# A change to a kernel

A Trainium2 kernel in raw Bass. Each change is traced through the code before it is run; then its result is given, and at the end why.

## The inputs

From the reference program:

~~~python
kernel_name = 'mk_flamingo_gated_d4_seqx_r8_6b1b33'
~~~

The reference program's inputs, by name, type and shape:

~~~text
x: float32 [4, 256, 256]
ctx_2048: float32 [4, 512, 256]
mask_BxS2_ik0: int32 [4, 512]
mask_BxS2_bk0: bool [4, 512]
g_xattn: float32 [4]
g_ffn: float32 [4]
L0_xattn_Wq: float32 [256, 256]
L0_xattn_bq: float32 [256]
L0_xattn_Wk: float32 [256, 256]
L0_xattn_bk: float32 [256]
L0_xattn_Wv: float32 [256, 256]
L0_xattn_bv: float32 [256]
L0_xattn_Wo: float32 [256, 256]
L0_xattn_bo: float32 [256]
L0_xattn_ln_gamma: float32 [256]
L0_xattn_ln_beta: float32 [256]
L0_xattn_residual_scale: float32 []
L0_ffn_gate_w: float32 [8, 256]
L0_ffn_w_gate: float32 [8, 256, 176]
L0_ffn_w_up: float32 [8, 256, 176]
L0_ffn_w_down: float32 [8, 176, 256]
L0_ffn_shgate_w: float32 [256]
L0_ffn_shw_gate: float32 [256, 352]
L0_ffn_shw_up: float32 [256, 352]
L0_ffn_shw_down: float32 [352, 256]
L1_ffn_router_w: float32 [256, 8]
L1_ffn_shared_gate: float32 [256, 256]
L1_ffn_shared_up: float32 [256, 256]
L1_ffn_shared_down: float32 [256, 256]
L1_ffn_w_gate: float32 [8, 256, 128]
L1_ffn_w_up: float32 [8, 256, 128]
L1_ffn_w_down: float32 [8, 128, 256]
L2_xattn_wq: float32 [256, 256]
L2_xattn_bq: float32 [256]
L2_xattn_wkv: float32 [512, 256]
L2_xattn_bkv: float32 [512]
L2_xattn_wp: float32 [256, 256]
L2_xattn_bp: float32 [256]
L2_ffn_up_weight: float32 [1024, 256]
L2_ffn_down_weight: float32 [256, 1024]
L2_ffn_up_scale: float32 [1024]
L2_ffn_down_scale: float32 [256]
L2_ffn_output_scale: float32 [1]
L3_xattn_context_lens: int32 [1]
L3_xattn_Wq: float32 [256, 256]
L3_xattn_bq: float32 [256]
L3_xattn_gq: float32 [256]
L3_xattn_Wk: float32 [256, 256]
L3_xattn_bk: float32 [256]
L3_xattn_gk: float32 [256]
L3_xattn_Wv: float32 [256, 256]
L3_xattn_bv: float32 [256]
L3_xattn_Wk_img: float32 [256, 256]
L3_xattn_bk_img: float32 [256]
L3_xattn_gk_img: float32 [256]
L3_xattn_Wv_img: float32 [256, 256]
L3_xattn_bv_img: float32 [256]
L3_xattn_Wo: float32 [256, 256]
L3_xattn_bo: float32 [256]
L3_ffn_gate_w: float32 [16, 256]
L3_ffn_w1: float32 [16, 352, 256]
L3_ffn_w2: float32 [16, 256, 176]
L3_ffn_shared_w1: float32 [704, 256]
L3_ffn_shared_w2: float32 [256, 352]
~~~

## The kernel

This version passes the check below. Parts that the changes do not touch are left out, as marked.

~~~python
from contextlib import ExitStack
import numpy as np
import concourse.bass as bass
from concourse import mybir
F32 = mybir.dt.float32
F32R = mybir.dt.float32r
I32 = mybir.dt.int32
U8 = mybir.dt.uint8
ACT = mybir.ActivationFunctionType
ALU = mybir.AluOpType
AX = mybir.AxisListType
P = 128
D = 256
KC = D // P
B = 4
S = 256
M = 512
T = B * S // P
QT = S // P
KT = M // P
NH = 16
HD = D // NH
NP = NH // 2
G = NH // 4
VW = HD + 1
IMG = 257
HALF = 512
SCALE = 1.0 / HD ** 0.5
EXP50P = float(np.exp(np.float64(50.0)))
EXP50N = float(np.exp(np.float64(-50.0)))
FAR = -float(2.0 ** 100)
MAGIC = 12582912.0
LN_EPS = 1e-5
RMS_EPS = 1e-6
FFN = [dict(E=8, K=2, H=176, HS=352), dict(E=8, K=2, H=128, HS=256), None,
       dict(E=16, K=6, H=176, HS=352)]
UNITS = [f["E"] * f["H"] + f["HS"] if f else 1024 for f in FFN]
TILES = [-(-u // P) for u in UNITS]
ROUTED = [0, 1, 3]
BG, BU, BS, BD, BW = 0, D, 2 * D, 2 * D + P, 3 * D + P
SU, SD, SS, SW = 0, D, 2 * D, 2 * D + 1
WQ, WK, WV, WO, WKI, WVI = range(6)
MATS = {0: 4, 2: 2, 3: 6}
BIAS = {(0, WQ): 0, (0, WK): 1, (0, WV): 2, (0, WO): 3, (2, WK): 4, (2, WV): 5,
        (3, WQ): 6, (3, WK): 7, (3, WV): 8, (3, WO): 9, (3, WKI): 10, (3, WVI): 11}
NB = len(BIAS) // 2
R3_KI, R3_K, R3_Q, R3_MIX = range(4)
ACC_DONE = {2: 2 * T, 3: 3 * T}
UNITS_OF_BATCH = 2 * NH
PARTS = 2 * G
def stage_steps(s, peak):
    a, r, d = s < B, peak and 1 <= s <= B, s >= 2
    plan = [(a, ("kv", s, 0)), (a, ("xt", s)), (r, ("neg", s - 1)), (a, ("kv", s, 1)), (a, ("kn", s, 0)),
            (a, ("st", s, 0)), (r, ("re", s - 1)), (d, ("dt", s - 2, 0)), (a, ("tk", s, 0)),
            (d, ("dt", s - 2, 1)), (a, ("kn", s, 1)), (a, ("st", s, 1)), (a, ("q", s)), (a, ("tk", s, 1)),
            (a, ("kn", s, 4)), (a, ("kn", s, 5)), (a, ("st", s, 4)), (a, ("st", s, 5)),
            (a, ("kv", s, 2)), (d, ("ot", s - 2)), (a, ("tq", s)), (a, ("kn", s, 2)), (a, ("st", s, 2)),
            (a, ("kv", s, 3)), (a, ("tk", s, 2)), (d, ("wo", s - 2)), (a, ("kn", s, 3)), (a, ("st", s, 3)),
            (s + 1 < B, ("ln", s + 1)), (a, ("tk", s, 3))]
    return [st for there, st in plan if there]
COST = {"kv": 2.0, "xt": 0.8, "neg": 0.5, "re": 3.5, "kn": 0.3, "st": 0.6, "tk": 1.7, "q": 1.5, "dt": 1.0,
        "ot": 0.8, "tq": 3.5, "ln": 0.8, "wo": 1.2, "mx": 1.25}
def head_steps(c):
    steps = []
    for u in range(UNITS_OF_BATCH):
        steps.append(("sc", c, u))
        if u % 4 == 2 and u >= 4:
            steps.append(("wg", c, u // 4 - 1))
        if u % 8 == 3 and u >= 8:
            steps.append(("ev", c, u // 8 - 1))
    return steps + [("wg", c, PARTS - 1), ("ev", c, G - 1)]
def order(peak):
    steps = [("ln", 0)]
    for s in range(B + 2):
        stage = stage_steps(s, peak)
        if peak and s < B:
            stage += [("mx", s, h) for h in range(NH)]
        heads = head_steps(s - 1) if 0 <= s - 1 < B else []
        lead = 0
        if heads:
            lead = stage.index(("re", s - 1)) + 1 if peak else 0
        steps += stage[:lead]
        whole = sum(COST[st[0]] for st in stage[lead:])
        so_far, n = 0.0, 0
        for st in stage[lead:]:
            steps.append(st)
            so_far += COST[st[0]]
            upto = min(len(heads), int(len(heads) * so_far / whole))
            steps += heads[n:upto]
            n = upto
        steps += heads[n:]
    return steps
def uses(st):
    if st[0] == "tk":
        return [("k", st[1], st[2], h) for h in range(2)]
    return [(st[0], st[1], qt, h) for qt in range(QT) for h in range(2)]
def rings(blk, peak):
    turn, exchange = {}, {}
    for st in order(peak):
        if st[0] in ("tk", "tq", "re"):
            for n, u in enumerate(uses(st)):
                ring = exchange if n % 2 else turn
                ring[u] = len(ring)
        elif st[0] == "dt":
            for part in range(2 if blk == 3 else 1):
                exchange[("dt", st[1], st[2], part)] = len(exchange)
        elif st[0] in ("xt", "ot", "wo"):
            exchange[st] = len(exchange)
    return turn, exchange
PROJ = {0: 0, 1: 1, 4: 2, 5: 3, 2: 4, 3: 5}
PROJ_USE = {0: 0, 1: 1, 4: 2, 5: 2, 2: 3, 3: 4}
PROJ_BANKS = (5, 2, 3)
def flamingo(nc, a, out):
    first = -(-nc.sbuf_base // 64) * 64
    top = [0]
    def at(name, offset, shape, dt=F32):
        return nc.alloc_sbuf_tensor_at(name, shape, dt, offset=first + offset)
    def size(shape, dt=F32):
        return int(np.prod(shape[1:])) * (1 if dt == U8 else 4)
    def sb(name, shape, dt=F32):
        offset = top[0]
        top[0] += -(-size(shape, dt) // 32) * 32
        assert first + top[0] <= nc.sbuf_usable_end, name
        return at(name, offset, shape, dt)
    def region(nbytes):
        offset = top[0]
        top[0] += nbytes
        return offset
    x = sb("x", [P, T, D])
    ctx_hi = sb("ctx_hi", [P, KC, B * M], F32R)
    ctx_lo = sb("ctx_lo", [P, KC, B * M], F32R)
    KREG = region(32768)
    kst = [at(f"keys{i}", KREG + i * 16384, [P, NP, M], F32R) for i in range(2)]
    ff_xh = at("ff_xh", KREG, [P, KC, B * S], F32R)
    ff_xl = at("ff_xl", KREG + 8192, [P, KC, B * S], F32R)
    ff_xn = at("ff_xn", KREG + 16384, [P, T, D])
    cn_raw = at("cn_raw", KREG + 24576, [P, 2, KT, D])
    mask_u8 = at("mask_u8", KREG, [P, B, M], U8)
    mask_row = at("mask_row", KREG + 2048, [P, M], F32R)
    QREG = region(32768)
    qst = [at(f"queries{i}", QREG + i * 16384, [P, 2, NP, S], F32R) for i in range(2)]
    ff_s = at("ff_s", QREG, [P, 2, HALF])
    ff_h = at("ff_h", QREG + 4096, [P, 2, HALF])
    ff_hh = at("ff_hh", QREG + 8192, [P, 2, HALF], F32R)
    ff_hl = at("ff_hl", QREG + 12288, [P, 2, HALF], F32R)
    cn_hi = at("cn_hi", QREG, [P, 2, KT, D], F32R)
    cn_lo = at("cn_lo", QREG + 8192, [P, 2, KT, D], F32R)
    VS = NH * VW + 16
    values = sb("values", [P, 2, 5, VS])
    PREG = region(24576)
    probs = at("probs", PREG, [P, 3, 4, 2 * S])
    ff_raw = at("ff_raw", PREG, [P, 2, BW])
    ff_wh = at("ff_wh", PREG + 2 * BW * 4, [P, 2, BW], F32R)
    ff_wl = at("ff_wl", PREG + 4 * BW * 4, [P, 2, 3 * D], F32R)
    pn = at("pn", KREG + 8192, [P, 2, M])
    pt_hi = at("pt_hi", KREG + 12288, [P, 2, KT, P], F32R)
    pt_lo = at("pt_lo", KREG + 16384, [P, 2, KT, P], F32R)
    ct_raw = at("ct_raw", PREG, [P, B, KC, M])
    bias_raw = at("bias_raw", PREG + 16384, [P, NB, D])
    w_hi = sb("w_hi", [P, 6, KC, D], F32R)
    WL = region(12288)
    w_lo = at("w_lo", WL, [P, 6, KC, D], F32R)
    w_raw = at("w_raw", WL, [P, 6, KC, D])
    w2_nat = at("w2_nat", WL + 4 * 2048, [P, 2, KC, D])
    w2_spread = at("w2_spread", WL, [P, 2, D])
    SREG = region(12288)
    stk = at("stack_k", SREG, [P, NH, 64], F32R)
    stq = at("stack_q", SREG + 4096, [P, 2, NH, 64], F32R)
    combine_t = at("combine_t", SREG, [P, B * S], F32R)
    rt = SREG + 4096
    rt_l = at("rt_l", rt, [P, T, 16])
    rt_w = at("rt_w", rt + 512, [P, T, 24])
    rt_o = at("rt_o", rt + 1280, [P, T, 24])
    rt_8 = at("rt_8", rt + 2048, [P, T, 8])
    rt_s = at("rt_s", rt + 2304, [P, 4, T])
    rt_c = at("rt_c", rt + 2432, [P, T, 18])
    gate_raw = at("gate_raw", rt + 3008, [P, KC, 16])
    gate_hi = at("gate_hi", rt + 3136, [P, KC, 16], F32R)
    gate_lo = at("gate_lo", rt + 3264, [P, KC, 16], F32R)
    o_t = sb("o_t", [P, G, 2 * S])
    kn = sb("kn", [P, 2, D])
    bias = sb("bias", [P, NB, D], F32R)
    rows = sb("rows", [P, 4, D])
    xn = sb("xn", [P, QT, D])
    xt_hi = sb("xt_hi", [P, KC, S], F32R)
    xt_lo = sb("xt_lo", [P, KC, S], F32R)
    o_n = sb("o_n", [P, QT, D])
    ot_hi, ot_lo = xt_hi, xt_lo
    o_tmp = sb("o_tmp", [P, D])
    consts = sb("consts", [P, 12])
    is_img, text_at, not_img = (consts[:, 4 * i:4 * i + 4] for i in range(3))
    ones = sb("ones", [P, 2 * P], F32R)
    zeros = ones[:, P:2 * P]
    ident_r = sb("ident_r", [P, P], F32R)
    ident = ident_r[:, :].bitcast(F32)
    ident_raw = at("ident_raw", KREG, [P, P])
    w2_diag = at("w2_diag", KREG + 4096, [P, 4, P])
    negmax = sb("negmax", [P, 2, QT, NH, 2])
    g_all = sb("g_all", [P, 8])
    stat = sb("stat", [P, 8, 6])
    mv = sb("mv", [P, T, 2])
    ve = sb("ve", [P, T])
    rstd = sb("rstd", [P, T])
    half_neg = sb("half_neg", [P, T])
    rms = sb("rms", [P, 3, 6])
    small = sb("small", [P, 64])
    aug0 = sb("aug0", [P, B * KT])
    aug3 = sb("aug3", [P, KT, 5])
    keep3 = sb("keep3", [P, KT])
    mask_i = sb("mask_i", [P, B * KT], I32)
    lens_i = sb("lens_i", [P, 1], I32)
    fscale = sb("fscale", [P, 2])
    scal = sb("scal", [P, 3])
    res_scale = scal[:, 0:1]
    psum_cm = nc.psum_tensor("psum", [P, 8, 512], F32)
    ctx = ExitStack()
    psum = ctx.enter_context(psum_cm)
    sems = {}
    def sem(name):
        if name not in sems:
            sems[name] = ctx.enter_context(nc.semaphore(name))
        return sems[name]
    def attention_events(kind, blk):
        peak = blk != 0
        turn, exchange = rings(blk, peak)
        return {"xn_done": B, "b_full": len(exchange), "b_done": len(exchange), "b_hi": 0 if blk == 2 else 2 * B,
                "pj_full": 5 * B, "kq_hi": 6 * B, "kq_st": 6 * B, "v_done": KT * B,
                "t_full": len(turn), "t_act": len(turn),
                "st_full": UNITS_OF_BATCH * B, "p_exp": UNITS_OF_BATCH * B, "p_done": 0 if peak else PARTS * B,
                "mx_full": QT * NH * B if peak else 0, "mx_done": QT * NH * B if peak else 0,
                "neg_done": B if peak else 0, "o_full": PARTS * B, "o_done": G * B,
                "on_done": QT * B if peak else 0, "ss_done": 6 * B if blk == 3 else 0,
                "kn_done": {0: 0, 2: 2 * B, 3: 6 * B}[blk],
                "pw": {0: 2 * B, 2: B, 3: 7 * B}[blk]}[kind]
    counted = {}
    def before_attention(kind, blk):
        if (kind, blk) not in counted:
            counted[kind, blk] = sum(attention_events(kind, g) for g in (0, 2, 3) if g < blk)
        return counted[kind, blk]
    ATTENTION_EVENTS = (
        "xn_done b_full b_hi b_done pj_full kq_hi kq_st ss_done kn_done v_done t_full t_act "
        "st_full p_exp p_done mx_full mx_done o_full o_done neg_done on_done pw_in pw_out").split()
    FF_EVENTS = (
        "f_xn f_xt f_hi f_lo f_rt f_cb f_ct f_cth f_ctd f_pin f_pout f_gf f_sd f_uf f_td f_cf f_hm f_hh "
        "f_hr f_dd f_w1h f_w1r f_w2h f_w2r f_acc f_gh f_gl f_re f_ree").split()
    MEMORY_EVENTS = ("c_xn c_xt c_hi c_lo c_cnh c_cnl c_sf c_mx c_pn c_tf c_th c_tl c_pv c_x c_pin c_pout "
                     "c_mr q_int q_t q_tc q_diag q_sp").split()
    LOADS = ([f"d_x{b}" for b in range(B)] + [f"d_ct{b}" for b in range(B)] + [f"d_w0{m}" for m in range(4)] +
             [f"d_w3{m}" for m in range(6)] +
             ("d_small d_bias d_w2 d_w2n d_rows0 d_rows2 d_rows3 d_rows3a d_gate d_mask1 d_down d_ff0 d_ff1 "
              "d_cn0 d_cn1 d_out").split())
    START = ("v_init ct_l0 ones_done beta_used bp_used z_done g_tanh ct_h ct_l w0_h w0_l bias_h bias_l w2_l "
             "w3_l aug_done").split()
    CHAINS = ["dve", "pool"]
    for name in ATTENTION_EVENTS + FF_EVENTS + MEMORY_EVENTS + LOADS + START + CHAINS:
        sem(name)
    chain = {"dve": 0, "pool": 0}
    def wait(eng, kind, n):
        if isinstance(n, int) and n <= 0:
            return
        eng.wait_ge(sems[kind], n)
    def link(eng, name, ins):
        chain[name] += 1
        ins.then_inc(sems[name], 1)
        eng.wait_ge(sems[name], chain[name])
    def then(ins, kind):
        ins.then_inc(sems[kind], 1)
    def passes(eng, dst, lhs, rhs, start=True, stop=True, groups=KC):
        pairs = [(i, j) for i in range(len(lhs)) for j in range(len(rhs)) if i + j < 2]
        n = 0
        for k in range(groups):
            for i, j in pairs:
                last = eng.matmul(dst, lhs[i](k), rhs[j](k), start=start and n == 0,
                                  stop=stop and n == groups * len(pairs) - 1, skip_group_check=True)
                n += 1
        return last
    def attention(blk):
        peak = blk != 0
        steps = order(peak)
        turn, exchange = rings(blk, peak)
        hi_steps = [e for e in sorted(exchange, key=exchange.get)
                    if e[0] == "xt" or e[0] == "ot"]
        two = blk == 3
        def w(eng, kind, n):
            if n > 0:
                eng.wait_ge(sems[kind], n + before_attention("pw" if kind[:2] == "pw" else kind, blk))
        def proj(b, i):
            return 6 * b + PROJ[i]
        def through_kn(i):
            return blk == 3 or (blk == 2 and i >= 4)
        def place(b, i):
            bank = PROJ_BANKS[(5 * b + PROJ_USE[i]) % 3]
            half = D if i == 5 else 0
            return psum[:, bank, half:half + D]
        def full(b, i):
            return 5 * b + PROJ_USE[i] + 1
        def wait_proj_free(eng, b, i):
            if peak and b:
                w(eng, "mx_done", QT * NH * b)
            use = 5 * b + PROJ_USE[i] - 3
# ... lines 301 to 310 left out
        def kn_count(b, i):
            return proj(b, i) + 1 if blk == 3 else 2 * b + (i - 4) + 1
        def parts(mat):
            p = [lambda c: w_hi[:, mat, c, :], lambda c: w_lo[:, mat, c, :]]
            return p[:1] if blk == 2 and mat in (WQ, WO) else p
        def add_bias(eng, dst, mat, m=P, stop=True):
            i = BIAS[(blk, mat)]
            s = i // NB * 64
            return eng.matmul(dst, ones[s:s + 64, 0:m], bias[s:s + 64, i % NB, :], start=False,
                              stop=stop, skip_group_check=True)
        def xslice(hi, lo, q):
            return [lambda c: hi[:, c, q * P:(q + 1) * P], lambda c: lo[:, c, q * P:(q + 1) * P]]
        def ctx_cols(b, lo_, hi_):
            return [lambda c: ctx_hi[:, c, b * M + lo_:b * M + hi_],
                    lambda c: ctx_lo[:, c, b * M + lo_:b * M + hi_]]
        def src_of(b, i):
            n = proj(b, i)
            return kn[:, n % 2, :] if through_kn(i) else place(b, i)
        def stack_of(i):
            return stk[:, :, :] if i < 4 else stq[:, i - 4]
        def put_turned(eng, copy, u, src, kind):
            pairs, cols = slice(4 * u[3], 4 * u[3] + 4), slice(u[2] * P, (u[2] + 1) * P)
            src = src.rearrange("p (j c) -> p j c", c=P)
            if u[0] == "k":
                ins = copy(eng, kst[u[1] % 2][:, pairs, cols], src)
            else:
                for half in range(2):
                    rows_ = slice(64 * half, 64 * half + 64)
                    ins = copy(eng, qst[u[1] % 2][rows_, half, pairs, cols], src[rows_])
            then(ins, kind)
        def pe(eng):
            def project(mats, dst, mm_lhs):
                for mat, m in mats:
                    last = passes(eng, dst[0:m], mm_lhs(m), parts(mat), stop=False)
                    if (blk, mat) in BIAS:
                        last = add_bias(eng, dst[0:m], mat, m)
                return last
            def kv(b, kt):
                if b == 0 and kt == 0:
                    if blk == 0:
# ... lines 351 to 369 left out
                then(project(mats[WV], psum[:, bank, D:2 * D], lhs), "pj_full")
            def xt(st):
                b = st[1]
                w(eng, "xn_done", b + 1)
                w(eng, "b_done", exchange[st])
                for c in range(KC):
                    for qt in range(QT):
                        last = eng.transpose(psum[:, 7, c * S + qt * P:c * S + (qt + 1) * P],
                                             xn[:, qt, c * P:(c + 1) * P], ident)
                then(last, "b_full")
            def q(b):
                if blk == 0 and b == 0:
                    eng.wait_ge(sems["w0_l"], 3)
                if blk == 2 and b == 0:
                    eng.wait_ge(sems["q_tc"], 2)
                w(eng, "b_done", exchange[("xt", b)] + 1)
                wait_proj_free(eng, b, 4)
                for qt in range(QT):
# ... lines 388 to 392 left out
            def turn_stacks(st):
                if st[0] == "tk":
                    w(eng, "kq_st", proj(st[1], st[2]) + 1)
                elif st[0] == "tq":
                    w(eng, "kq_st", proj(st[1], 5) + 1)
                else:
                    w(eng, "neg_done", st[1] + 1)
                for n, use in enumerate(uses(st)):
# ... lines 401 to 411 left out
                    then(last, "b_full" if n % 2 else "t_full")
            def dt(b, qt):
                w(eng, "o_done", G * (b + 1))
                for part in range(2 if two else 1):
                    w(eng, "b_done", exchange[("dt", b, qt, part)])
                    for g in range(G):
                        last = eng.transpose(psum[:, 7, g * P:(g + 1) * P],
                                             o_t[:, g, part * S + qt * P:part * S + (qt + 1) * P], ident)
                    then(last, "b_full")
            def ot(st):
                w(eng, "b_done", exchange[st])
                if peak:
                    w(eng, "on_done", QT * (st[1] + 1))
                for c in range(KC):
                    for qt in range(QT):
                        last = eng.transpose(psum[:, 7, c * S + qt * P:c * S + (qt + 1) * P],
                                             o_n[:, qt, c * P:(c + 1) * P], ident)
                then(last, "b_full")
            def wo(st):
                if blk == 0 and st[1] == 0:
                    eng.wait_ge(sems["w0_l"], 4)
                w(eng, "b_done", exchange[st])
                for qt in range(QT):
                    lhs = xslice(ot_hi, ot_lo, qt)
                    dst = psum[:, 7, qt * S:(qt + 1) * S]
                    last = passes(eng, dst, lhs[:1] if blk == 2 else lhs, parts(WO),
                                  stop=blk == 2)
                    if blk != 2:
                        last = add_bias(eng, dst, WO)
                then(last, "b_full")
            def wait_turned(kind, b, h):
                for ring, done, half in ((turn, "t_act", 0), (exchange, "b_done", 1)):
                    if half == h // (NH // 2):
                        last = max(ring[(kind, b, QT - 1, half)], ring[("k", b, KT - 1, half)])
                        w(eng, done, last + 1)
            def scores(c, u):
                n = UNITS_OF_BATCH * c + u
                if u in (0, UNITS_OF_BATCH // 2):
                    wait_turned("re" if peak else "tq", c, u // 2)
                w(eng, "p_exp", n - 1)
                part, j = divmod(u, 4)
# ... lines 453 to 460 left out
            def maxima(b, h):
                if h == 0:
                    w(eng, "kn_done" if blk == 3 else "kq_st", 6 * (b + 1))
                if h in (0, NH // 2):
                    wait_turned("tq", b, h)
                for qt in range(QT):
                    n = QT * (NH * b + h) + qt
                    w(eng, "mx_done", n - 2)
                    last = eng.matmul(psum[:, PROJ_BANKS[n % 3], :],
                                      qst[b % 2][:, h % 2, h // 2, qt * P:(qt + 1) * P],
                                      kst[b % 2][:, h // 2, :], start=True, stop=True)
                    then(last, "mx_full")
            def weigh(c, part):
                g, half = divmod(part, 2)
                n = PARTS * c + part
                if half == 0:
                    w(eng, "o_done", G * c + g)
                if peak:
                    w(eng, "p_exp", 4 * (n + 1))
                else:
# ... lines 481 to 498 left out
            for st in steps:
                if st[0] == "kv":
                    kv(st[1], st[2])
                elif st[0] == "xt":
                    xt(st)
                elif st[0] == "q":
                    q(st[1])
                elif st[0] in ("tk", "tq", "re"):
                    turn_stacks(st)
                elif st[0] == "dt":
                    dt(st[1], st[2])
                elif st[0] == "ot":
                    ot(st)
                elif st[0] == "wo":
                    wo(st)
                elif st[0] == "sc":
                    scores(st[1], st[2])
                elif st[0] == "mx":
                    maxima(st[1], st[2])
                elif st[0] == "wg":
                    weigh(st[1], st[2])
        def act(eng):
# ... lines 521 to 524 left out
            def square(b, i):
                n = proj(b, i)
                w(eng, "kq_st", n - 1)
                w(eng, "pj_full", full(b, i))
                ins = eng.activation(kn[:, n % 2, :], place(b, i), ACT.Square,
                                     accum_out=rms[:, 0, n % 6:n % 6 + 1])
                then(ins, "ss_done")
            def kv(b, kt):
                if two:
                    square(b, kt)
# ... lines 535 to 537 left out
                def put(slot, scale=1.0):
                    dst = values[:, b % 2, slot, 0:NH * VW].rearrange("p (h c) -> p h c", c=VW)
                    return eng.activation(dst[:, :, 0:HD], src, ACT.Copy, scale=scale)
# ... lines 541 to 545 left out
            def stack(b, i):
# ... lines 547 to 556 left out
                else:
                    if b:
                        w(eng, "b_full", exchange[("re" if peak else "tq", b - 1, i - 4, 1)] + 1)
                    places = slice(0, 2)
                dst = stack_of(i).rearrange("p h (s c) -> p h s c", c=HD)[:, :, places, :]
                src = src_of(b, i).rearrange("p (h one c) -> p h one c", one=1, c=HD)
                then(eng.activation(dst, src.to_broadcast([P, NH, 2, HD]), ACT.Copy), "kq_hi")
            def exponentials(c, u):
                n = UNITS_OF_BATCH * c + u
                w(eng, "st_full", n + 1)
                if u % 4 == 0:
                    w(eng, "o_full", n // 4 - 2)
                then(eng.activation(probs[:, n // 4 % 3, u % 4, :], psum[:, n % 2, :], ACT.Exp, scale=SCALE),
                     "p_exp")
            def evacuate(c, g):
                w(eng, "o_full", PARTS * c + 2 * (g + 1))
                if g == 0:
                    w(eng, "b_full", exchange[("dt", c - 1, QT - 1, int(two))] + 1 if c else 0)
                wd = 2 * S if two else S
                then(eng.activation(o_t[:, g, 0:wd], psum[:, 4, 0:wd], ACT.Copy), "o_done")
            for st in steps:
                if st[0] == "kv":
                    kv(st[1], st[2])
                elif st[0] == "q" and two:
                    for qt in range(QT):
                        square(st[1], 4 + qt)
                elif st[0] == "st":
                    stack(st[1], st[2])
                elif st[0] in ("tk", "tq", "re"):
                    for use in uses(st)[::2]:
                        w(eng, "t_full", turn[use] + 1)
                        put_turned(eng, lambda e, dst, src: e.activation(dst, src, ACT.Copy), use,
                                   psum[:, 6, :], "t_act")
                elif st in hi_steps and blk != 2:
                    w(eng, "b_full", exchange[st] + 1)
                    dst = xt_hi if st[0] == "xt" else ot_hi
                    then(eng.activation(dst[:, :, :].rearrange("p c t -> p (c t)"), psum[:, 7, :],
                                        ACT.Copy), "b_hi")
# ... lines 595 to 598 left out
        def pool_root(eng, n, src, dst, width, times=None):
            w(eng, "pw_in", n + 1)
            ins = eng.tensor_tensor(dst, src, half_neg[:, 0:width], ALU.pow)
            if times is not None:
                link(eng, "pool", ins)
                ins = eng.tensor_tensor(dst, dst, times, ALU.mult)
            then(ins, "pw_out")
        def pool(eng):
            n = 0
            for st in steps:
                if st[0] == "ln":
                    pool_root(eng, n, ve[:, 0:QT], rstd[:, 0:QT], QT)
                    n += 1
                elif two and st[0] == "kv":
                    i = PROJ[st[2]]
                    pool_root(eng, n, rms[:, 1, i:i + 1], rms[:, 2, i:i + 1], 1, keep3[:, st[2]:st[2] + 1])
                    n += 1
                elif two and st[0] == "q":
                    for qt in range(QT):
                        i = PROJ[4 + qt]
                        pool_root(eng, n, rms[:, 1, i:i + 1], rms[:, 2, i:i + 1], 1)
                        n += 1
                elif blk == 0 and st[0] == "wo":
                    pool_root(eng, n, ve[:, 2:2 + QT], rstd[:, 2:2 + QT], QT)
                    n += 1
        def dve(eng):
            roots = [0]
            root_of = {}
            def dl(ins):
                link(eng, "dve", ins)
            def ask_root(ins, key):
                then(ins, "pw_in")
                root_of[key] = roots[0]
                roots[0] += 1
            def quantize(src, qt, slot):
                sc = small[:, slot:slot + 1]
                inv = small[:, slot + 1:slot + 2]
                dl(eng.tensor_reduce(sc, src, AX.X, ALU.max, apply_absolute_value=True))
                dl(eng.tensor_scalar(sc, sc, 1.0 / 127.0, 1e-8, ALU.mult, ALU.max))
                dl(eng.reciprocal(inv, sc))
                dl(eng.tensor_scalar(src, src, inv, MAGIC, ALU.mult, ALU.add))
                return eng.tensor_scalar(src, src, -MAGIC, 127.0, ALU.add, ALU.min)
            def ln(b):
                if blk == 0 and b:
                    eng.wait_ge(sems[f"d_x{b}"], 16)
                if b:
                    w(eng, "b_full", exchange[("xt", b - 1)] + 1)
                for qt in range(QT):
                    last = eng.bn_stats(stat[:, qt, :], x[:, QT * b + qt, :])
# ... lines 648 to 650 left out
                dl(last)
                ask_root(eng.tensor_scalar(ve[:, 0:QT], mv[:, 0:QT, 1], LN_EPS, None, ALU.add), ("ln", b))
                w(eng, "pw_out", root_of[("ln", b)] + 1)
                for qt in range(QT):
                    ins = eng.tensor_scalar(xn[:, qt, :], x[:, QT * b + qt, :], mv[:, qt, 0:1],
# ... lines 656 to 660 left out
            def mean_square(n):
                w(eng, "ss_done", n + 1)
                ask_root(eng.tensor_scalar(rms[:, 1, n % 6:n % 6 + 1], rms[:, 0, n % 6:n % 6 + 1],
                                           1.0 / D, RMS_EPS, ALU.mult, ALU.add), n)
            def kn_step(b, i):
                n = proj(b, i)
                w(eng, "kq_hi", n - 1)
                dst = kn[:, n % 2, :]
                if two:
                    if i < 4:
# ... lines 671 to 684 left out
            def stack(b, i):
# ... lines 686 to 695 left out
                if i < 4 and blk != 2:
# ... lines 697 to 699 left out
                    eng.tensor_copy(st_[:, :, at_:at_ + wd],
                                    cols.rearrange("p (one c) -> p one c", one=1).to_broadcast([P, NH, wd]))
                if i >= 4 and peak:
                    eng.memset(st_[:, :, 48:52].bitcast(F32), 0.0)
                lane = st_.rearrange("p h (s c) -> p h s c", c=HD)
                at_lo = 1 if i < 4 else 2
                then(eng.tensor_tensor(lane[:, :, at_lo, :],
                                       src_of(b, i).rearrange("p (h c) -> p h c", c=HD),
                                       lane[:, :, 0, :].bitcast(F32), ALU.subtract), "kq_st")
            def neg(b):
                w(eng, "mx_done", QT * NH * (b + 1))
                wd = 2 if two else 1
                for part in range(2):
# ... lines 713 to 722 left out
                    else:
                        then(ins, "neg_done")
            def dt(b, qt):
                inv = small[:, 32:48]
                o = o_n[:, qt, :].rearrange("p (h c) -> p h c", c=HD)
                for part in range(2 if two else 1):
                    e = exchange[("dt", b, qt, part)]
                    w(eng, "b_full", e + 1)
                    got = psum[:, 7, :].rearrange("p (h c) -> p h c", c=32)
# ... lines 732 to 747 left out
            def exchange_lo(st):
                e = exchange[st]
                hi, lo = (xt_hi, xt_lo) if st[0] == "xt" else (ot_hi, ot_lo)
                flat = lambda t: t[:, :, :].rearrange("p c t -> p (c t)")
                if blk == 2:
                    w(eng, "b_full", e + 1)
                    ins = eng.tensor_scalar(flat(hi), psum[:, 7, :], -127.0, None, ALU.max)
                else:
                    w(eng, "b_hi", hi_steps.index(st) + 1)
                    ins = eng.tensor_tensor(flat(lo), psum[:, 7, :], flat(hi).bitcast(F32), ALU.subtract)
                then(ins, "b_done")
            def wo(st):
                b, e = st[1], exchange[st]
                w(eng, "b_full", e + 1)
# ... lines 762 to 779 left out
                if blk == 0:
# ... lines 781 to 787 left out
                    ask_root(eng.tensor_scalar(ve[:, 2:2 + QT], mv[:, 2:2 + QT, 1], LN_EPS, None, ALU.add),
                             ("wo", b))
                    w(eng, "pw_out", root_of[("wo", b)] + 1)
                    for qt in range(QT):
                        ins = eng.tensor_scalar(o_n[:, qt, :], o_n[:, qt, :], mv[:, 2 + qt, 0:1],
# ... lines 793 to 806 left out
            def clip(c, part):
                n = PARTS * c + part
                w(eng, "p_exp", 4 * (n + 1))
                pr = probs[:, n % 3, :, :].rearrange("p j c -> p (j c)")
                then(eng.tensor_scalar(pr, pr, EXP50N, EXP50P, ALU.max, ALU.min), "p_done")
            def maxima(b, h):
                for qt in range(QT):
                    n = QT * (NH * b + h) + qt
                    w(eng, "mx_full", n + 1)
                    bank = psum[:, PROJ_BANKS[n % 3], :]
                    dst = negmax[:, b % 2, qt, h, :]
                    if two:
                        eng.tensor_reduce(dst[:, 0:1], bank[:, 0:IMG], AX.X, ALU.max, negate=True)
                        ins = eng.tensor_reduce(dst[:, 1:2], bank[:, IMG:M], AX.X, ALU.max, negate=True)
                    else:
                        ins = eng.tensor_reduce(dst[:, 0:1], bank, AX.X, ALU.max, negate=True)
                    then(ins, "mx_done")
# ... lines 824 to 833 left out
            for st in steps:
                if st[0] == "ln":
                    ln(st[1])
                elif st[0] == "kv" and two:
                    mean_square(proj(st[1], st[2]))
                elif st[0] == "q" and two:
                    for qt in range(QT):
                        mean_square(proj(st[1], 4 + qt))
                elif st[0] == "kn" and through_kn(st[2]):
                    kn_step(st[1], st[2])
                elif st[0] == "st":
                    stack(st[1], st[2])
                elif st[0] == "neg":
                    neg(st[1])
                elif st[0] in ("tk", "tq", "re"):
                    for use in uses(st)[1::2]:
                        w(eng, "b_full", exchange[use] + 1)
                        put_turned(eng, lambda e, dst, src: e.tensor_copy(dst, src), use, psum[:, 7, :],
                                   "b_done")
                elif st[0] in ("xt", "ot"):
                    exchange_lo(st)
                elif st[0] == "dt":
                    dt(st[1], st[2])
                elif st[0] == "wo":
                    wo(st)
                elif st[0] == "sc" and not peak and st[2] % 4 == 3:
                    clip(st[1], st[2] // 4)
                elif st[0] == "mx":
                    maxima(st[1], st[2])
        return pe, act, pool, dve
# ... lines 864 to 883 left out
    def feed_forward(f):
        sign = f == 2
        tiles = TILES[f]
        N = 2 * tiles
        E = 0 if sign else FFN[f]["E"]
        K = 0 if sign else FFN[f]["K"]
        EL = E + 2 if f == 0 else E
        EC = E + 1
        def before(kind):
            return sum(counts(g, kind) for g in range(f))
        def w(eng, kind, n):
            if isinstance(n, int) and before(kind) + n <= 0:
                return
            eng.wait_ge(sems[kind], n + before(kind))
        def w_tile(eng, slot, j):
            eng.wait_ge(sems[f"d_ff{slot}"], (j + (before(f"f_d{slot}") + 1)) * 16)
        def over_tiles(eng, step):
            pairs = (tiles - 1) // 2
            with eng.Fori(0, pairs) as i:
                step(i * 2 + 1, 1, i)
                step(i * 2 + 2, 0, i + 1)
            if tiles % 2 == 0:
                step(tiles - 1, 1, tiles // 2 - 1)
        def acc(t):
            return psum[:, t // 2, t % 2 * D:(t % 2 + 1) * D]
        def wcols(base, c0, slot):
            return lambda c: base[:, slot, c0 + c * P:c0 + (c + 1) * P]
        def tokens(hf):
            return [lambda c: ff_xh[:, c, hf * HALF:(hf + 1) * HALF],
                    lambda c: ff_xl[:, c, hf * HALF:(hf + 1) * HALF]]
        def pe(eng):
            def gate(n, slot, hf):
                w(eng, "f_hm" if sign else "f_sd", n - 1)
                lhs = [wcols(ff_wh, BG, slot)] + ([] if sign else [wcols(ff_wl, BG, slot)])
                then(passes(eng, psum[:, 4 + hf, :], lhs, tokens(hf)), "f_gf")
            def up(n, slot, hf):
                w(eng, "f_td", n)
                lhs = [wcols(ff_wh, BU, slot), wcols(ff_wl, BU, slot)]
                then(passes(eng, psum[:, 6, :], lhs, tokens(hf)), "f_uf")
            def spread(n, slot, hf):
                w(eng, "f_hm", n)
                then(eng.matmul(psum[:, 7, :], ff_wh[0:64, slot, BS:BS + P],
                                combine_t[0:64, hf * HALF:(hf + 1) * HALF], start=True, stop=True), "f_cf")
# ... lines 927 to 940 left out
            def clear_sums():
                for bank in range(4):
                    eng.matmul(psum[:, bank, :], zeros, ff_xh[:, 0, 0:HALF], start=True, stop=False,
                               skip_group_check=True)
# ... lines 945 to 980 left out
            def step(tile, slot, j):
                for hf in range(2):
                    n = tile * 2 + hf
                    if hf == 0:
                        w(eng, "f_w1h" if sign else "f_w1r", tile + 1)
                    gate(n, slot, hf)
                    down(n - 2, tile - 1, 1 - slot, hf)
                    if not sign:
                        up(n, slot, hf)
                        spread(n, slot, hf)
# ... lines 991 to 993 left out
        def act(eng):
            def half_hi(n, hf):
                w(eng, "f_hm", n + 1)
                w(eng, "f_dd", n - 1)
                then(eng.activation(ff_hh[:, hf, :], ff_h[:, hf, :], ACT.Copy), "f_hh")
            def split_up(tile, slot, j):
                w_tile(eng, slot, j)
                if sign:
                    w(eng, "f_hm", tile * 2 - 2)
                    w(eng, "f_gf", tile * 2 - 2)
                    eng.activation(fscale[:, slot:slot + 1], ff_raw[:, slot, SS:SS + 1], ACT.Copy)
                    ins = eng.activation(ff_wh[:, slot, SU:SU + D], ff_raw[:, slot, SU:SU + D], ACT.Sign)
                else:
                    w(eng, "f_cf", tile * 2 - 2)
                    ins = eng.activation(ff_wh[:, slot, 0:BD], ff_raw[:, slot, 0:BD], ACT.Copy)
                then(ins, "f_w1h")
            def split_down(tile, slot):
                w(eng, "f_dd", tile * 2 - 2)
                c0 = SD if sign else BD
                then(eng.activation(ff_wh[:, slot, c0:c0 + D], ff_raw[:, slot, c0:c0 + D],
                                    ACT.Sign if sign else ACT.Copy), "f_w2h")
            def silu(n, hf):
                w(eng, "f_gf", n + 1)
                w(eng, "f_hm", n - 1)
                then(eng.activation(ff_s[:, hf, :], psum[:, 4 + hf, :], ACT.Silu), "f_sd")
            split_up(0, 0, 0)
            split_down(0, 0)
            for i in range(4):
# ... lines 1022 to 1025 left out
                if i == 1 and not sign:
                    eng.wait_ge(sems["d_gate"], 16 * (ROUTED.index(f) + 1))
                    then(eng.activation(gate_hi[:, :, :], gate_raw[:, :, :], ACT.Copy), "f_gh")
            if tiles > 1:
# ... lines 1030 to 1044 left out
            def step(tile, slot, j, more=True):
                for hf in range(2):
                    n = tile * 2 + hf
                    if not sign:
                        silu(n, hf)
                    if more and hf == 0:
                        split_up(tile + 1, 1 - slot, j + slot)
                    half_hi(n - 1, 1 - hf)
                    if more and hf == 1:
                        split_down(tile + 1, 1 - slot)
# ... lines 1055 to 1076 left out
            def lo(tile, slot):
                w(eng, "f_w1h", tile + 1)
                then(eng.tensor_tensor(ff_wl[:, slot, 0:2 * D], ff_raw[:, slot, 0:2 * D],
                                       ff_wh[:, slot, 0:2 * D].bitcast(F32), ALU.subtract), "f_w1r")
                w(eng, "f_w2h", tile + 1)
                then(eng.tensor_tensor(ff_wl[:, slot, 2 * D:3 * D], ff_raw[:, slot, BD:BD + D],
                                       ff_wh[:, slot, BD:BD + D].bitcast(F32), ALU.subtract), "f_w2r")
# ... lines 1084 to 1088 left out
            def dl(ins):
                link(eng, "dve", ins)
# ... lines 1091 to 1119 left out
            def gated(n, hf):
                w(eng, "f_sd", n + 1)
                w(eng, "f_uf", n + 1)
                then(eng.tensor_tensor(ff_s[:, hf, :], ff_s[:, hf, :], psum[:, 6, :], ALU.mult), "f_td")
            def weighted(n, hf):
                w(eng, "f_cf", n + 1)
                w(eng, "f_td", n + 1)
                w(eng, "f_hh", n - 1)
                then(eng.tensor_tensor(ff_h[:, hf, :], ff_s[:, hf, :], psum[:, 7, :], ALU.mult), "f_hm")
            def relu(n, hf, tile, slot):
                w(eng, "f_gf", n + 1)
                if hf == 0:
                    w(eng, "f_w1h", tile + 1)
                w(eng, "f_hr", n - 1)
                then(eng.tensor_scalar(ff_h[:, hf, :], psum[:, 4 + hf, :], fscale[:, slot:slot + 1], 0.0,
                                       ALU.mult, ALU.max), "f_hm")
            def half_lo(n, hf):
                w(eng, "f_hh", n + 1)
                then(eng.tensor_tensor(ff_hl[:, hf, :], ff_h[:, hf, :], ff_hh[:, hf, :].bitcast(F32),
                                       ALU.subtract), "f_hr")
# ... lines 1140 to 1183 left out
            def step(tile, slot, j):
                for hf in range(2):
                    n = tile * 2 + hf
                    if sign:
                        relu(n, hf, tile, slot)
                        half_lo(n - 1, 1 - hf)
                    else:
                        gated(n, hf)
                        half_lo(n - 1, 1 - hf)
                        weighted(n, hf)
# ... lines 1194 to 1208 left out
            def load(tile, slot, j):
                w(eng, free, tile - 1)
                eng.dma_start(ff_raw[:, slot, 0:width], blocks[bass.ds(tile, 1), :, :].rearrange(
                    "one p c -> p (one c)")).then_inc(sems[f"d_ff{slot}"], 16)
# ... lines 1213 to 1223 left out
        def turn_x(b):
            wait(eng, "c_xn", b + 1)
            wait(eng, "c_lo", b)
            for c in range(KC):
                for qt in range(QT):
                    last = eng.transpose(psum[:, 3, c * S + qt * P:c * S + (qt + 1) * P],
                                         xn[:, qt, c * P:(c + 1) * P], ident)
            then(last, "c_xt")
# ... lines 1232 to 1244 left out
        def turn_p(i):
            wait(eng, "c_pn", i + 1)
            wait(eng, "c_tl", i - 1)
            for kt in range(KT):
                last = eng.transpose(psum[:, 6 + i % 2, kt * P:(kt + 1) * P],
                                     pn[:, i % 2, kt * P:(kt + 1) * P], ident)
            then(last, "c_tf")
        def weigh(i):
            b = i // QT
            wait(eng, "q_tc", 2)
            wait(eng, "c_tl", i + 1)
            wait(eng, "c_cnl", b + 1)
            wait(eng, "c_x", i - 1)
            then(passes(eng, psum[:, i % 2, 0:D],
                        [lambda c: pt_hi[:, i % 2, c, :], lambda c: pt_lo[:, i % 2, c, :]],
                        [lambda c: cn_hi[:, b % 2, c, :], lambda c: cn_lo[:, b % 2, c, :]],
                        groups=KT), "c_pv")
# ... lines 1262 to 1284 left out
        def x_hi(b):
            wait(eng, "c_xt", b + 1)
            then(eng.activation(xt_hi[:, :, :].rearrange("p c t -> p (c t)"), psum[:, 3, :], ACT.Copy), "c_hi")
        def context_hi(b):
            eng.wait_ge(sems[f"d_cn{b % 2}"], 16 * (b // 2 + 1))
            if b == 0:
                eng.wait_ge(sems["f_dd"], 2 * TILES[0])
            wait(eng, "c_pv", QT * (b - 1))
            then(eng.activation(cn_hi[:, b % 2], cn_raw[:, b % 2], ACT.Copy), "c_cnh")
# ... lines 1294 to 1311 left out
    def memory_pool(eng):
        for b in range(B):
            wait(eng, "c_pin", b + 1)
            then(eng.tensor_tensor(rstd[:, 0:QT], ve[:, 0:QT], half_neg[:, 0:QT], ALU.pow), "c_pout")
    def memory_dve(eng):
        def dl(ins):
            link(eng, "dve", ins)
        def ln(b):
            wait(eng, "c_xt", b)
            for qt in range(QT):
# ... lines 1322 to 1332 left out
        def x_lo(b):
            wait(eng, "c_hi", b + 1)
            then(eng.tensor_tensor(xt_lo[:, :, :].rearrange("p c t -> p (c t)"), psum[:, 3, :],
                                   xt_hi[:, :, :].rearrange("p c t -> p (c t)").bitcast(F32), ALU.subtract),
                 "c_lo")
        def context_lo(b):
            wait(eng, "c_cnh", b + 1)
            then(eng.tensor_tensor(cn_lo[:, b % 2], cn_raw[:, b % 2], cn_hi[:, b % 2].bitcast(F32),
                                   ALU.subtract), "c_cnl")
        ln(0)
        eng.wait_ge(sems["d_mask1"], 16)
        for b in range(B):
# ... lines 1345 to 1370 left out
        for i in range(T + 2):
# ... lines 1372 to 1378 left out
            if b1 < B and i % 2 == 0:
                ln(b1)
            if b1 < B and i % 2:
                x_lo(b1)
# ... lines 1383 to 1405 left out
    def attention_over(eng, blk):
        for kind in ("o_full", "b_done"):
            eng.wait_ge(sems[kind], before_attention(kind, blk) + attention_events(kind, blk))
# ... lines 1409 to 1411 left out
        def load(dst, src, name):
            eng.dma_start(dst, src).then_inc(sems[name], 16)
        def spread_row(dst, src, name):
            load(dst, src.rearrange("(one n) -> one n", one=1).to_broadcast([P, D]), name)
# ... lines 1416 to 1496 left out
        def split(mats, ready, done):
            for i, m in enumerate(mats):
                ready(i, m)
                link(eng, "pool", eng.tensor_copy(w_hi[:, m], w_raw[:, m]))
                then(eng.tensor_tensor(w_lo[:, m], w_raw[:, m], w_hi[:, m].bitcast(F32), ALU.subtract), done)
# ... lines 1502 to 1511 left out
        def w_part(m):
            eng.wait_ge(sems[f"d_w0{m}"], 16)
            then(eng.activation(w_hi[:, m], w_raw[:, m], ACT.Copy), "w0_h")
        def context(b):
            eng.wait_ge(sems[f"d_ct{b}"], 16)
            then(eng.activation(ctx_hi[:, :, b * M:(b + 1) * M], ct_raw[:, b], ACT.Copy), "ct_h")
# ... lines 1518 to 1540 left out
        def w_part(n, m):
            eng.wait_ge(sems["w0_h"], n)
            then(eng.tensor_tensor(w_lo[:, m], w_raw[:, m], w_hi[:, m].bitcast(F32), ALU.subtract), "w0_l")
# ... lines 1544 to 1590 left out
    def _(eng):
        eng.wait_ge(sems["d_small"], 16 * 7)
        eng.wait_ge(sems["ones_done"], 3)
        heads0[0](eng)
        ff[0][0](eng)
        memory_pe(eng)
        ff[1][0](eng)
        heads2[0](eng)
        ff[2][0](eng)
        heads3[0](eng)
        ff[3][0](eng)
    ctx.close()
def kernel(**inputs):
# ... lines 1604 to 1606 left out
    def chunks(m):
        return m.reshape(KC, P, -1).transpose(1, 0, 2)
# ... lines 1609 to 1625 left out
    def units(m):
        return m.transpose(1, 0, 2).reshape(D, -1)
# ... lines 1628 to 1678 left out
    for name, value in arrays.items():
        value = np.ascontiguousarray(value)
        given[f"in_{name}"] = value
        aps[name] = nc.dram_tensor(f"in_{name}", value.shape, mybir.dt.from_np(value.dtype),
                                   kind="ExternalInput").ap()
    out = nc.dram_tensor("out", (B * S, D), F32, kind="ExternalOutput").ap()
# ... lines 1685 to 1688 left out
~~~

## The check

Each version is built for the chip and then run in the instruction-level simulator with its race detector on. The run must end, and the outputs must be finite and agree with the reference within bounds. A version can fail by a data race, a semaphore race, a deadlock, NaN or inf, wrong values, a read of memory that it has not written, or a refusal by the build. The simulator fills memory that was never written with NaN and refuses most reads of bytes that still belong to an earlier tile.

## Change 1, to the kernel above

~~~diff
--- before.py
+++ after.py
@@ -51,15 +51,15 @@
 def stage_steps(s, peak):
     a, r, d = s < B, peak and 1 <= s <= B, s >= 2
     plan = [(a, ("kv", s, 0)), (a, ("xt", s)), (r, ("neg", s - 1)), (a, ("kv", s, 1)), (a, ("kn", s, 0)),
-            (a, ("st", s, 0)), (r, ("re", s - 1)), (d, ("dt", s - 2, 0)), (a, ("tk", s, 0)),
-            (d, ("dt", s - 2, 1)), (a, ("kn", s, 1)), (a, ("st", s, 1)), (a, ("q", s)), (a, ("tk", s, 1)),
-            (a, ("kn", s, 4)), (a, ("kn", s, 5)), (a, ("st", s, 4)), (a, ("st", s, 5)),
-            (a, ("kv", s, 2)), (d, ("ot", s - 2)), (a, ("tq", s)), (a, ("kn", s, 2)), (a, ("st", s, 2)),
-            (a, ("kv", s, 3)), (a, ("tk", s, 2)), (d, ("wo", s - 2)), (a, ("kn", s, 3)), (a, ("st", s, 3)),
-            (s + 1 < B, ("ln", s + 1)), (a, ("tk", s, 3))]
+            (r, ("re", s - 1, 0)), (a, ("st", s, 0)), (d, ("dt", s - 2, 0)), (r, ("re", s - 1, 1)),
+            (a, ("tk", s, 0)), (d, ("dt", s - 2, 1)), (a, ("kn", s, 1)), (a, ("st", s, 1)), (a, ("q", s)),
+            (a, ("kn", s, 4)), (a, ("kn", s, 5)), (a, ("tk", s, 1)), (a, ("st", s, 4)), (a, ("st", s, 5)),
+            (a, ("kv", s, 2)), (a, ("tq", s, 0)), (a, ("kn", s, 2)), (d, ("ot", s - 2)), (a, ("st", s, 2)),
+            (a, ("tq", s, 1)), (a, ("kv", s, 3)), (a, ("tk", s, 2)), (d, ("wo", s - 2)), (a, ("kn", s, 3)),
+            (a, ("st", s, 3)), (s + 1 < B, ("ln", s + 1)), (a, ("tk", s, 3))]
     return [st for there, st in plan if there]
-COST = {"kv": 2.0, "xt": 0.8, "neg": 0.5, "re": 3.5, "kn": 0.3, "st": 0.6, "tk": 1.7, "q": 1.5, "dt": 1.0,
-        "ot": 0.8, "tq": 3.5, "ln": 0.8, "wo": 1.2, "mx": 1.25}
+COST = {"kv": 2.0, "xt": 0.8, "neg": 0.5, "re": 1.8, "kn": 0.3, "st": 0.6, "tk": 1.7, "q": 1.5, "dt": 1.0,
+        "ot": 0.8, "tq": 1.8, "ln": 0.8, "wo": 1.2, "mx": 1.25}
 def head_steps(c):
     steps = []
     for u in range(UNITS_OF_BATCH):
@@ -78,7 +78,7 @@
         heads = head_steps(s - 1) if 0 <= s - 1 < B else []
         lead = 0
         if heads:
-            lead = stage.index(("re", s - 1)) + 1 if peak else 0
+            lead = stage.index(("re", s - 1, QT - 1)) + 1 if peak else 0
         steps += stage[:lead]
         whole = sum(COST[st[0]] for st in stage[lead:])
         so_far, n = 0.0, 0
@@ -91,9 +91,7 @@
         steps += heads[n:]
     return steps
 def uses(st):
-    if st[0] == "tk":
-        return [("k", st[1], st[2], h) for h in range(2)]
-    return [(st[0], st[1], qt, h) for qt in range(QT) for h in range(2)]
+    return [("k" if st[0] == "tk" else st[0], st[1], st[2], h) for h in range(2)]
 def rings(blk, peak):
     turn, exchange = {}, {}
     for st in order(peak):
~~~

### Trace

1. Hunks in order.
- `stage_steps`: "re" and "tq" become two steps each, with a third field 0 or 1. Between them stand `st 0` and `dt 0` (for "re"), and `kn 2`, `ot`, `st 2` (for "tq"). `tk 1` moves behind `kn 4` and `kn 5`; `ot` moves behind `tq 0`. Touched, among others: banks 6 and 7, `stk`, `stq`, `kst`, `qst`, `xt_hi`, `t_full`, `t_act`, `b_full`, `b_done`, `b_hi`.
- `COST`: "re" and "tq" go from 3.5 to 1.8, which moves head steps.
- `order`: `lead` ends after `("re", s - 1, QT - 1)`.
- `uses`: every turning step gives two uses.

2. Do ring keys still match their readers? `uses(("tq", 1, 0))` gives `("tq",1,0,0)` and `("tq",1,0,1)`, and `uses(("tk",1,3))` gives `("k",1,3,0)` and `("k",1,3,1)`. The ACT wait `exchange[("re" if peak else "tq", b - 1, i - 4, 1)]` and `wait_turned` use four fields with qt third, so they match. Per batch non-peak: 4 "tk" and 2 "tq" give 6 entries in `turn`, as 4 + 2 did before. `t_full`, `t_act`, `b_full` and `b_done` totals come from `len(...)` and stay equal.

3. Parity. PE signals `"b_full" if n % 2 else "t_full"`, ACT takes `uses(st)[::2]`, DVE takes `[1::2]`. With two uses, n=0 (h=0) goes to bank 6 and ACT, n=1 (h=1) to bank 7 and DVE. Before, n = 0..3 gave h = 0,1,0,1, so each entry keeps its engine. The printed branches of `turn_stacks` read `st[1]` for "re" and "tq", which is still the batch. Its transposes are left out.

4. Is `lead` found? Stage s=1, peak: `("re",0,1)` is present since r holds. At s=4: `neg 3, re(3,0), dt(2,0), re(3,1), dt(2,1), ot 2, wo 2`; the index is 3 and lead is 4. At s=5 heads is empty and no lookup is made. Scores of s-1 thus follow both "re" halves, and `wait_turned` waits for `max(...)` of the qt=1 entry and k3, which is the later entry in each ring.

5. Can `dt(s-2,0)` inside the lead stall? It waits `o_done` at G*(s-1). Heads of s-2 all lie in stage s-1, their tail added by `steps += heads[n:]`. At s=2 it needs 4 evacuations of batch 0, all earlier in every queue.

6. Could changed costs put `ev(c,0)` in front of `dt(c-1,1)`? ACT's `evacuate` at g=0 waits for the b_full of `("dt", c - 1, QT - 1, int(two))`, so that order would be a cycle if PE's next `weigh` wait on `o_done`, which needs `ev(c,0)`, also came before `dt(c-1,1)`. Heads number 32+8+4 = 44. `ev 0` is the 15th: 12 scores (u=0..11), wg0, wg1, then ev0.
- Peak, s=2 or 3: after the lead the stage costs 24.2 plus 16*1.25 = 44.2. After tk0, int(44*1.7/44.2) = 1 head is out; dt1 comes next.
- Peak, s=4: dt1 is the first step behind the lead and is appended before any head.
- Non-peak, s=2 or 3: whole is 6.7 + 24.2 = 30.9. After tk0 so_far is 8.4 and int(11.96) = 11 heads are out, below 15.
- Non-peak, s=4: whole is 4.0; after dt0 11 heads are out, then dt1.
So dt1 precedes ev0 in every stage, and `o_t` is transposed before it is overwritten.

7. Stack buffers. The sequence on `stk` is st0, tk0, st1, tk1, st2, tk2, st3, tk3, as before: each restack still follows its turn. ACT's wait lines for i<4 are left out, but their target entries lie earlier in the list. `stq[:, qt]`: st4 of batch s waits for the exchange entry of re(s-1,0) with h=1. The h=0 transpose was issued before it on PE, and the Trainium skill (TensorE page) states that matmuls complete in program order, so both reads are over. st5 waits the same way on re(s-1,1). Between tq0 and tq1 only `stk` is written (st2), and neg of that batch comes a stage later.

8. Does st0 between the two "re" halves hurt? Its data goes to `stk`, while re(s-1,1) reads `stq`. `neg_done` is asked as `st[1] + 1` by both halves, and DVE's `neg(s-1)` stands before both.

9. `qst`. re(s-1,·) overwrites `qst[(s-1)%2]` after `neg`, and neg waits `mx_done` at 32*s, so maxima have read it. tq(s,·) writes `qst[s%2]`; its last readers, the scores of s-2, were issued on PE in stage s-1, before the transposes whose full signals gate both copies. Rows 0:64 and 64:128 are both written for each qt, h.

10. `ot` now sits between tq0 and tq1, sharing bank 7. PE waits `b_done` at `exchange[st]`, so tq0's h=1 entry is drained. ACT writes `ot_hi` (the bytes of `xt_hi`) after ot's `b_full`, which follows q's matmuls on PE. DVE waits `b_hi` before reading bank 7 after ACT, so the two engines do not meet in the bank. The following tq1 exchange comes after ot in the ring, so the same counting protects it. `hi_steps` keeps xt and ot in ring order, and `wo` still follows `ot`, before the next `xt`. In block 2 DVE alone makes the exchange copy.

11. Projection counters. Stack order is 0,1,4,5,2,3 and kn order is the same, matching `PROJ`. kn4 now comes before tk1: it waits `kq_hi` at 6b+1 (st0), kn5 at 6b+2 (st1), both earlier in ACT. `square` for kv2 asks `kq_st` 6b+3, meaning st4, also earlier. In block 3 `kn` slot 0 for n=6b+2 had its last reader in st0. The uses 0..4 of `PROJ_BANKS` keep their order kv0, kv1, q, kv2, kv3. kv3 reuses the bank of use 1, consumed by st1, and kv2 that of use 0, consumed by st0. The body of `wait_proj_free` is left out, but those producers precede the reuse.

12. Are pool roots permuted? The steps that ask (kv, q, wo, ln) keep their relative order, so `pw_in` and `rms` slots pair as before. On DVE kn5 is followed by tk1, and kn2 by ot, which read PSUM rather than the kn results; the stack step still takes its lanes after ACT's `kq_hi`.

13. Weighing. Every printed wait points to an earlier step of the one shared list, or to the same one, so no cycle appears. The riskiest new access is the `ot_hi` write between the two query turns, closed by the `b_full` wait at `exchange[st] + 1` together with `b_hi`. The nearest scheduling hazard is ev0 against dt1, closed by 11 heads against position 15. Left-out stack waits leave a small doubt. The forecast is a pass.

Verdict before the run: it passes the check (chance of passing: 90 in 100).

### Result

The version passed the check.

## Why change 1 passed

A near version deadlocked:

~~~text
DeadlockException: Deadlock detected!
simulate(): machine quiescent with 18 timeline(s) still parked — deadlock:
  core 0 I-10330: parked on SemWait { wait: SyncWait { sync_type: semaphore, id: 106, ant_name: Some("kq_st"), wait_mode: sem_ge_imm, wait_value: Some(50), wait_reg: None }, receive_overhead_ns: 12 }
  core 0 I-2063: parked on SemWait { wait: SyncWait { sync_type: semaphore, id: 106, ant_name: Some("kq_st"), wait_mode: sem_ge_imm, wait_value: Some(50), wait_reg: None }, receive_overhead_ns: 4 }
[cut]
~~~

From that version to this one:

~~~diff
--- before.py
+++ after.py
@@ -53,5 +53,5 @@
     plan = [(a, ("kv", s, 0)), (a, ("xt", s)), (r, ("neg", s - 1)), (a, ("kv", s, 1)), (a, ("kn", s, 0)),
             (r, ("re", s - 1, 0)), (a, ("st", s, 0)), (d, ("dt", s - 2, 0)), (r, ("re", s - 1, 1)),
-            (a, ("tk", s, 0)), (d, ("dt", s - 2, 1)), (a, ("kn", s, 1)), (a, ("q", s)), (a, ("st", s, 1)),
+            (a, ("tk", s, 0)), (d, ("dt", s - 2, 1)), (a, ("kn", s, 1)), (a, ("st", s, 1)), (a, ("q", s)),
             (a, ("kn", s, 4)), (a, ("kn", s, 5)), (a, ("tk", s, 1)), (a, ("st", s, 4)), (a, ("st", s, 5)),
             (a, ("kv", s, 2)), (a, ("tq", s, 0)), (a, ("kn", s, 2)), (d, ("ot", s - 2)), (a, ("st", s, 2)),
~~~

The easiest place to break is the ACT queue around `("st", s, 1)` and `("q", s)` in block 3. There "q" runs `square(st[1], 4 + qt)`. With n = `proj(b, 5)` = 6b+3, `w(eng, "kq_st", n - 1)` demands stack 1's signal, 6b+2. DVE gives that signal only after ACT's `kq_hi` for the same stack: its subtraction uses `lane[:, :, 0, :]`, which ACT writes (the printed lines show the operands; DVE's wait is left out). So ACT must issue `st 1` before `q`. The pass rests on `(a, ("st", s, 1)), (a, ("q", s))`, which the change keeps.

The near version swapped those two steps. Blocks 0 and 2 add 24 + 24 = 48 to `kq_st`, so batch 0 of block 3 waits for 50, the printed `wait_value`. ACT would park in the second `square` with its `kq_hi` copy behind it. DVE could not reach stack 1 either: its `mean_square` under "q" stands in front and waits for that square's `ss_done`. PE's tk 1 asks for the same 50 (`proj` + 1 = 2). The two instructions shown are likely these; the message names no engine. Blocks 0 and 2 never call `square`, which fits a stop at 50.

The other squares look back safely: kv 2 needs st 4 and kv 3 needs st 5, both issued earlier. The rule comes from the code: an in-order queue must not wait for a signal that depends on its own later instruction.

On a chip. No chip run of this version is shown, and a pass in the simulator leaves that open.

The trace in hindsight. Step 11 came closest: it traced `square` for kv2 ("asks `kq_st` 6b+3, meaning st4"), but not the two squares in "q", where the near version stopped. Step 13's "Every printed wait points to an earlier step", or to the same one, holds, yet that wait was not traced.

Step 6, "Peak, s=2 or 3 ... plus 16*1.25 = 44.2": true for s=2; at s=3 `ln` is absent, giving 23.4 + 20 = 43.4, still 1 head. "Non-peak, s=2 or 3: whole is 30.9 ... 11 heads": at s=3 it is 30.1 and int(12.28) = 12, still below 15. Step 13's "11 heads against position 15" inherits this.

Step 11's "consumed by st1" and "consumed by st0" do not hold in block 3: there `src_of` gives `kn`, so the stacks do not read the projection banks; `square` reads them in front of the kn steps. The order stays safe, since kn 0 and kn 1 also precede the reuse.

Steps 3, 7 and 11 leaned on left-out bodies (`turn_stacks`, `stack`, `wait_proj_free`); the pass settles them for the simulator only.

To carry over. When steps of a list shared by in-order engine queues are reordered, evaluate every wait of each moved step and its neighbours, block by block, and check that the producer's signal does not depend on a later instruction of the waiting queue; here `square` under "q" needs stack 1.
